# Per-layer delay between the aggregation matmuls and the vector engine's accumulator adds

A Trainium2 kernel in raw Bass, reviewed for correctness before it was run.

## The reference

~~~python
import numpy as np
import jax
import jax.numpy as jnp
def _softmax(x, axis=-1):
    return jax.nn.softmax(x, axis=axis)
def _gelu(x):
    return jax.nn.gelu(x, approximate=True)
def _silu(x):
    return jax.nn.silu(x)
def _sigmoid(x):
    return jax.nn.sigmoid(x)
def _layernorm(x, axis=-1, eps=1e-05):
    m = jnp.mean(x, axis=axis, keepdims=True)
    v = jnp.var(x, axis=axis, keepdims=True)
    return (x - m) / jnp.sqrt(v + eps)
def _scatter_add(tgt, idx, src, axis=0):
    return tgt.at[idx].add(src)
def _segment_sum(src, seg, n):
    return jax.ops.segment_sum(src, seg, n)
kernel_name = 'mk_gnn_ffn_d2_gnn_r16_515367'
def setup_inputs(seed: int=0):
    np.random.seed(seed)
    _w = jnp.asarray
    def _rec_inputs():
        import jax
        import jax.numpy as jnp
        _gk = jax.random.key(seed)
        x = -0.0003929 + 0.9999 * jax.random.normal(jax.random.fold_in(_gk, 1), (6250, 256), jnp.float32)
        src = jax.random.randint(jax.random.fold_in(_gk, 2), (100000,), 0, 6250, jnp.int32)
        dst = jax.random.randint(jax.random.fold_in(_gk, 3), (100000,), 0, 6250, jnp.int32)
        _o = jnp.argsort(dst, stable=True)
        src = src[_o]
        dst = dst[_o]
        edge_weight = jax.random.uniform(jax.random.fold_in(_gk, 13), (100000,), jnp.float32, 0.0, 0.999999)
        return (x, src, dst, edge_weight)
    x, src, dst, edge_weight = _rec_inputs()
    def _L0_gnn_setup():
        import jax, jax.numpy as jnp
        import numpy as np
        N_NODES = 4096
        N_EDGES = 65536
        HEADS = 4
        HEAD_DIM = 64
        DIM = 256
        BN_EPS = 1e-05
        key = jax.random.key(seed)
        k1, k2, k3, k4 = jax.random.split(key, 4)
        features = jax.random.normal(k1, (N_NODES, DIM), dtype=jnp.float32)
        src = jax.random.randint(k2, (N_EDGES,), 0, N_NODES, dtype=jnp.int64)
        dst = jax.random.randint(k3, (N_EDGES,), 0, N_NODES, dtype=jnp.int64)
        W_src = jax.random.normal(k4, (DIM, HEADS * HEAD_DIM), dtype=jnp.float32) * (1.0 / np.sqrt(DIM))
        gamma = jnp.ones((DIM,), dtype=jnp.float32)
        beta = jnp.zeros((DIM,), dtype=jnp.float32)
        return {'features': features, 'src': src, 'dst': dst, 'W_src': W_src, 'gamma': gamma, 'beta': beta}
    _L0_gnn_all = _L0_gnn_setup()
    _L0_gnn_in = {k: v for k, v in _L0_gnn_all.items() if k in ('W_src', 'gamma', 'beta')}
    del _L0_gnn_all
    def _L0_ffn_setup():
        import jax, jax.numpy as jnp
        import numpy as np
        C = 256
        HID = 1024
        E = 8
        TEMP = 1.0
        key = jax.random.key(seed)
        ks = jax.random.split(key, 7)
        x = jax.random.normal(ks[0], (8, 1024, C), dtype=jnp.float32)
        W1 = jax.random.normal(ks[1], (C, HID), dtype=jnp.float32) * 0.02
        b1 = jnp.zeros((HID,), dtype=jnp.float32)
        Wg = jax.random.normal(ks[2], (HID, E), dtype=jnp.float32) * 0.02
        bg = jnp.zeros((E,), dtype=jnp.float32)
        Wd = jax.random.normal(ks[3], (E, HID, C), dtype=jnp.float32) * 0.02
        bd = jnp.zeros((E, C), dtype=jnp.float32)
        return {'x': x, 'W1': W1, 'b1': b1, 'Wg': Wg, 'bg': bg, 'Wd': Wd, 'bd': bd}
    _L0_ffn_all = _L0_ffn_setup()
    _L0_ffn_in = {k: v for k, v in _L0_ffn_all.items() if k in ('W1', 'b1', 'Wg', 'bg', 'Wd', 'bd')}
    del _L0_ffn_all
    def _L1_gnn_setup():
        import jax, jax.numpy as jnp
        import numpy as np
        N_NODES = 6250
        N_EDGES = 100000
        D = 256
        key = jax.random.key(seed)
        ks = jax.random.split(key, 8)
        h6_all = jax.random.normal(ks[0], (N_NODES, D), dtype=jnp.float32)
        edge_index = jax.random.randint(ks[1], (2, N_EDGES), 0, N_NODES, dtype=jnp.int64)
        edge_weight = jax.random.uniform(ks[2], (N_EDGES,), dtype=jnp.float32)
        s = 1.0 / np.sqrt(D)
        W = jax.random.normal(ks[3], (D, D), dtype=jnp.float32) * s
        b = jnp.zeros((D,), dtype=jnp.float32)
        W1 = jax.random.normal(ks[4], (D, D), dtype=jnp.float32) * s
        b1 = jnp.zeros((D,), dtype=jnp.float32)
        W2 = jax.random.normal(ks[5], (D, D), dtype=jnp.float32) * s
        b2 = jnp.zeros((D,), dtype=jnp.float32)
        return {'h6_all': h6_all, 'edge_index': edge_index, 'edge_weight': edge_weight, 'W': W, 'b': b, 'W1': W1, 'b1': b1, 'W2': W2, 'b2': b2}
    _L1_gnn_all = _L1_gnn_setup()
    _L1_gnn_in = {k: v for k, v in _L1_gnn_all.items() if k in ('W', 'b', 'W1', 'b1', 'W2', 'b2')}
    del _L1_gnn_all
    def _L1_ffn_setup():
        import jax, jax.numpy as jnp
        import numpy as np
        D_MODEL = 256
        EXPERT_DIM = 512
        NUM_EXPERTS = 8
        TOP_K = 2
        SEQ_LEN = 128
        BATCH = 2
        key = jax.random.key(seed)
        ks = jax.random.split(key, 8)
        s = 0.02
        x = jax.random.normal(ks[0], (SEQ_LEN, BATCH, D_MODEL), dtype=jnp.float32)
        Wg = jax.random.normal(ks[1], (D_MODEL, NUM_EXPERTS), dtype=jnp.float32) * s
        bg = jax.random.normal(ks[2], (NUM_EXPERTS,), dtype=jnp.float32) * s
        bias = jnp.zeros((NUM_EXPERTS,), dtype=jnp.float32)
        W1 = jax.random.normal(ks[3], (NUM_EXPERTS, D_MODEL, EXPERT_DIM), dtype=jnp.float32) * s
        b1 = jax.random.normal(ks[4], (NUM_EXPERTS, EXPERT_DIM), dtype=jnp.float32) * s
        W2 = jax.random.normal(ks[5], (NUM_EXPERTS, EXPERT_DIM, D_MODEL), dtype=jnp.float32) * s
        b2 = jax.random.normal(ks[6], (NUM_EXPERTS, D_MODEL), dtype=jnp.float32) * s
        return {'x': x, 'Wg': Wg, 'bg': bg, 'bias': bias, 'W1': W1, 'b1': b1, 'W2': W2, 'b2': b2}
    _L1_ffn_all = _L1_ffn_setup()
    _L1_ffn_in = {k: v for k, v in _L1_ffn_all.items() if k in ('Wg', 'bg', 'bias', 'W1', 'b1', 'W2', 'b2')}
    del _L1_ffn_all
    return {'x': x, 'src': src, 'dst': dst, 'edge_weight': edge_weight, 'L0_gnn_W_src': _L0_gnn_in['W_src'], 'L0_gnn_gamma': _L0_gnn_in['gamma'], 'L0_gnn_beta': _L0_gnn_in['beta'], 'L0_ffn_W1': _L0_ffn_in['W1'], 'L0_ffn_b1': _L0_ffn_in['b1'], 'L0_ffn_Wg': _L0_ffn_in['Wg'], 'L0_ffn_bg': _L0_ffn_in['bg'], 'L0_ffn_Wd': _L0_ffn_in['Wd'], 'L0_ffn_bd': _L0_ffn_in['bd'], 'L1_gnn_W': _L1_gnn_in['W'], 'L1_gnn_b': _L1_gnn_in['b'], 'L1_gnn_W1': _L1_gnn_in['W1'], 'L1_gnn_b1': _L1_gnn_in['b1'], 'L1_gnn_W2': _L1_gnn_in['W2'], 'L1_gnn_b2': _L1_gnn_in['b2'], 'L1_ffn_Wg': _L1_ffn_in['Wg'], 'L1_ffn_bg': _L1_ffn_in['bg'], 'L1_ffn_bias': _L1_ffn_in['bias'], 'L1_ffn_W1': _L1_ffn_in['W1'], 'L1_ffn_b1': _L1_ffn_in['b1'], 'L1_ffn_W2': _L1_ffn_in['W2'], 'L1_ffn_b2': _L1_ffn_in['b2']}
def reference(x, src, dst, edge_weight, L0_gnn_W_src, L0_gnn_gamma, L0_gnn_beta, L0_ffn_W1, L0_ffn_b1, L0_ffn_Wg, L0_ffn_bg, L0_ffn_Wd, L0_ffn_bd, L1_gnn_W, L1_gnn_b, L1_gnn_W1, L1_gnn_b1, L1_gnn_W2, L1_gnn_b2, L1_ffn_Wg, L1_ffn_bg, L1_ffn_bias, L1_ffn_W1, L1_ffn_b1, L1_ffn_W2, L1_ffn_b2):
    import jax
    import jax.numpy as jnp
    def _L0_gnn_ref(features, src, dst, W_src, gamma, beta):
        import jax, jax.numpy as jnp
        import numpy as np
        N_NODES = 4096
        N_EDGES = 65536
        HEADS = 4
        HEAD_DIM = 64
        DIM = 256
        BN_EPS = 1e-05
        n = features.shape[0]
        feat_src = (features @ W_src).reshape(n, HEADS, HEAD_DIM)
        msgs = feat_src[src]
        sums = jax.ops.segment_sum(msgs, dst, num_segments=n)
        deg = jax.ops.segment_sum(jnp.ones((msgs.shape[0],), dtype=features.dtype), dst, num_segments=n)
        rst = sums / jnp.maximum(deg, 1.0)[:, None, None]
        rst = rst + features.reshape(n, HEADS, HEAD_DIM)
        x = rst.reshape(n, DIM)
        mean = jnp.mean(x, axis=0)
        var = jnp.mean(jnp.square(x - mean), axis=0)
        x = (x - mean) * jax.lax.rsqrt(var + BN_EPS) * gamma + beta
        return jax.nn.relu(x)
    def _L0_ffn_ref(x, W1, b1, Wg, bg, Wd, bd):
        import jax, jax.numpy as jnp
        import numpy as np
        C = 256
        HID = 1024
        E = 8
        TEMP = 1.0
        orig_shape = x.shape
        xf = x.reshape(-1, orig_shape[-1])
        H = jax.nn.gelu(xf @ W1 + b1, approximate=False)
        probs = jax.nn.softmax((H @ Wg + bg) / TEMP, axis=-1)
        assign = jnp.argmax(probs, axis=-1)
        out = jnp.zeros_like(xf)
        for e in range(Wd.shape[0]):
            y = H @ Wd[e] + bd[e]
            sel = (assign == e)[:, None]
            out = out + jnp.where(sel, probs[:, e:e + 1] * y, 0.0)
        return out.reshape(orig_shape)
    def _L1_gnn_ref(h6_all, edge_index, edge_weight, W, b, W1, b1, W2, b2):
        import jax, jax.numpy as jnp
        import numpy as np
        N_NODES = 6250
        N_EDGES = 100000
        D = 256
        N = h6_all.shape[0]
        row, col = (edge_index[0], edge_index[1])
        sl = jnp.arange(N, dtype=edge_index.dtype)
        row_sl = jnp.concatenate([row, sl])
        col_sl = jnp.concatenate([col, sl])
        ew_sl = jnp.concatenate([edge_weight, jnp.ones((N,), dtype=edge_weight.dtype)])
        deg = jax.ops.segment_sum(ew_sl, row_sl, num_segments=N)
        dinv = jnp.where(deg > 0, jax.lax.rsqrt(deg), 0.0)
        norm = dinv[row_sl] * ew_sl * dinv[col_sl]
        xw = h6_all @ W
        msgs = xw[col_sl] * norm[:, None]
        h7 = jax.ops.segment_sum(msgs, row_sl, num_segments=N) + b
        h = jax.nn.relu(h7 @ W1 + b1)
        out = h @ W2 + b2
        return out
    def _L1_ffn_ref(x, Wg, bg, bias, W1, b1, W2, b2):
        import jax, jax.numpy as jnp
        import numpy as np
        D_MODEL = 256
        EXPERT_DIM = 512
        NUM_EXPERTS = 8
        TOP_K = 2
        SEQ_LEN = 128
        BATCH = 2
        x_flat = x.reshape(-1, D_MODEL)
        gate_logits = x_flat @ Wg + bg + bias
        topk_vals, topk_idx = jax.lax.top_k(gate_logits, TOP_K)
        topk_w = jax.nn.softmax(topk_vals, axis=-1)
        combine = (jax.nn.one_hot(topk_idx, NUM_EXPERTS, dtype=x.dtype) * topk_w[..., None]).sum(axis=1)
        h = jax.nn.relu(jnp.einsum('td,edh->teh', x_flat, W1) + b1)
        y = jnp.einsum('teh,ehd->ted', h, W2) + b2
        out = jnp.einsum('ted,te->td', y, combine)
        return out.reshape(x.shape)
    edge_index = jnp.stack([src, dst])
    x = x + _L0_gnn_ref(_layernorm(x, axis=-1), src, dst, L0_gnn_W_src, L0_gnn_gamma, L0_gnn_beta)
    x = x + _L0_ffn_ref(_layernorm(x, axis=-1)[None], L0_ffn_W1, L0_ffn_b1, L0_ffn_Wg, L0_ffn_bg, L0_ffn_Wd, L0_ffn_bd)[0]
    x = x + _L1_gnn_ref(_layernorm(x, axis=-1), edge_index, edge_weight, L1_gnn_W, L1_gnn_b, L1_gnn_W1, L1_gnn_b1, L1_gnn_W2, L1_gnn_b2)
    x = x + _L1_ffn_ref(_layernorm(x, axis=-1)[None], L1_ffn_Wg, L1_ffn_bg, L1_ffn_bias, L1_ffn_W1, L1_ffn_b1, L1_ffn_W2, L1_ffn_b2)[0]
    return x
_drawn_inputs = setup_inputs
def setup_inputs(seed=0):
    import zlib
    import numpy as np
    out = dict(_drawn_inputs(seed))
    spreads = {'L0_gnn_gamma': (1.0, 0.2),
     'L0_gnn_beta': (0.0, 0.1),
     'L0_ffn_b1': (0.0, 0.8),
     'L0_ffn_bg': (0.0, 0.562),
     'L0_ffn_bd': (0.0, 0.776),
     'L1_gnn_b': (0.0, 0.27),
     'L1_gnn_b1': (0.0, 0.32),
     'L1_gnn_b2': (0.0, 0.1),
     'L1_ffn_bias': (0.0, 0.403)}
    factors = {'L0_ffn_W1': 3.948,
     'L0_ffn_Wg': 4.243,
     'L0_ffn_Wd': 4.691,
     'L1_ffn_bg': 16.631,
     'L1_ffn_b1': 34.746,
     'L1_ffn_b2': 6.228}
    for name, (base, spread) in spreads.items():
        noise = np.random.default_rng([zlib.crc32(name.encode()), seed]).standard_normal(out[name].shape)
        drawn = base * np.exp(spread * noise) if base else spread * noise
        out[name] = jnp.asarray(drawn.astype(out[name].dtype))
    for name, factor in factors.items():
        out[name] = (out[name] * factor).astype(out[name].dtype)
    return out
~~~

## The kernel before

This version passed the check below.

Parts that the change does not touch are left out, as marked.

~~~python
import numpy as np
import concourse.bass as bass
from concourse import mybir
from concourse.bass import IndirectOffsetOnAxis, ds
F32 = mybir.dt.float32
I32 = mybir.dt.int32
U16 = mybir.dt.uint16
U32 = mybir.dt.uint32
BF16 = mybir.dt.bfloat16
ALU = mybir.AluOpType
ACT = mybir.ActivationFunctionType
AX = mybir.AxisListType
ENG = mybir.EngineType
P = 128
N = 6250
D = 256
T = -(-N // P)
LAST = N - (T - 1) * P
KD = D // P
NE = 100000
CH = -(-NE // P)
EC = CH
EL = NE - (P - 1) * EC
ITEMS = CH + T - 1
IJ = -(-ITEMS // P)
AW = D + 1
REC = 2
# ... lines 28 to 33 left out
RB = 8
RBATCHES = -(-T // RB)
LN_EPS = 1e-5
BN_EPS = 1e-5
GC = 4
GB = 4
GW1 = GB * GC
NGRP = -(-EC // GW1)
TG = 17
ROUNDS = [(a, min(TG, NGRP - a)) for a in range(0, NGRP, TG)]
BATCHES = -(-EC // GC)
LO = 64
HOTS = 8
COUNT_EVERY = 3
SUMS_AT = COUNT_EVERY * T + 3
PLACES_AT, ROUND = 17, T + GW1
CHUNKS = [(a, min(10, NGRP - a)) for a in range(0, NGRP, 10)]
CASTS = [("first", r) for r in range(len(ROUNDS))] + [("rows", c) for c in range(len(CHUNKS))]
CASTS_AT = [10, 30, 50, 70, 84, 98, 112, 126]
SLOW, SLOW_AT, SLOW_EVERY = 0, 366, 6
RING = 12
RING = 12
G7 = 7
G2 = 2
HALVES = 33
MARGIN = 9
STEP = 2
HEADS = -(-T // G2)
HIGH, LOW = 7, 8
DIGITS = 16
ECP = -(-EC // DIGITS) * DIGITS
COLS = DIGITS * HIGH
class Steps:
    def __init__(self, nc, engine, name):
        self.engine = engine
        self.done = nc.alloc_semaphore(name)
# ... lines 70 to 74 left out
def build(nc, x, src, dst, edge_weight, g0_w, g0_gamma, g0_beta, f0_w1, f0_b1, f0_wg, f0_bg, f0_wd,
# ... lines 76 to 85 left out
    def small(name, n, dt=F32):
        return nc.alloc_sbuf_tensor(name, [P, n], dt)
# ... lines 88 to 91 left out
    X = nc.alloc_sbuf_tensor("x_rows", [P, T, D], F32)
    XN = nc.alloc_sbuf_tensor("normed", [P, T * D], F32)
    XNt = XN[:, :].rearrange("p (t d) -> p t d", d=D)
    C = nc.alloc_sbuf_tensor("acc_or_weights", [P, E0 * KH0 * D], F32)
    R = nc.alloc_sbuf_tensor("ring_or_weights", [P, 4096], F32)
    rec_space = nc.alloc_sbuf_tensor("edge_records_by_src", [P, 3 * EC], F32)[:, :]
    rec1 = rec_space[:, 0:2 * EC].rearrange("p (e r) -> p e r", r=2)
    row_at = rec_space[:, 2 * EC:2 * EC + NGRP].bitcast(I32)
    posr = nc.alloc_sbuf_tensor("edge_positions", [P, EC], F32)
# ... lines 101 to 108 left out
    mv = nc.alloc_sbuf_tensor("mean_var", [P, T, 2], F32)
    rstd = small("rstd", T)
    deg = small("node_degree", T)
    stats = nc.alloc_sbuf_tensor("bn_stats_ring", [P, 4, 6], F32)
# ... lines 113 to 125 left out
    bank = [nc.alloc_psum_tensor(f"bank{k}", [P, 512], F32) for k in range(8)]
    def scratch_dram(name, shape):
        return nc.dram_tensor(name, shape, F32, kind="Internal").ap()
    rec_d = scratch_dram("edges_by_dst", (CH * P, REC))
    item_d = scratch_dram("items_by_src", ((IJ * P + 1) * P, 2))
    ZERO_W = (IJ * P + 1) * 2
# ... lines 132 to 247 left out
    GATE_COLS = 4
# ... lines 249 to 254 left out
    NG = 6
# ... lines 256 to 278 left out
    GROUPS = T // G7
# ... lines 280 to 284 left out
    NX = 6
# ... lines 286 to 306 left out
    def ring_loads(l, k):
        return l * len(range(k, ITEMS, RING)) + (len(range(k % NG, SLOTS0, NG)) if l and k < 2 * NG else 0)
    lo_done, hi_done, deg_done, neg_lo_made, lo_abs = sem("lo_done"), sem("hi_done"), sem("deg_done"), sem("neg_lo_made"), sem("lo_abs")
    agg1_ready, placed1, first_done = sem("ones_columns_set"), sem("placed1"), sem("first_layer_summed")
# ... lines 311 to 342 left out
    X_LOADS = (1, 1, 2)
    def hid_stores(k):
        return X_LOADS[k] + len(range(k, T, 3))
    TOKEN_STORES = GROUPS + 1
# ... lines 347 to 350 left out
    EVEN = 112
# ... lines 352 to 357 left out
    EDGES = 48
    X_PARTS = ((0, G7), (G7, 3 * G7), (3 * G7, T - 1))
# ... lines 360 to 469 left out
        g.affine_select(out=ones_last[:, :], in_=ones[:, :], compare_op=ALU.is_gt, fill=0.0, base=LAST,
                        pattern=[[0, P]], channel_multiplier=-1)
        for h in range(HIGH):
            if h:
                g.wait_ge(same_set, h)
            g.affine_select(out=same_col, in_=same_col, compare_op=ALU.not_equal, fill=1.0, base=-h * DIGITS,
                            pattern=[[0, LOW], [-1, DIGITS]], channel_multiplier=1).then_inc(same_set, 1)
        g.affine_select(out=row_digit, in_=row_digit, compare_op=ALU.is_gt, fill=0.0, base=1,
                        pattern=[[-DIGITS, HIGH]], channel_multiplier=1).then_inc(consts_made, 1)
        g.wait_ge(consts_made, 1)
        g.affine_select(out=row_digit, in_=row_digit, compare_op=ALU.is_gt, fill=0.0, base=DIGITS,
                        pattern=[[DIGITS, HIGH]], channel_multiplier=-1)
        g.affine_select(out=ident[:, :], in_=ident[:, :], compare_op=ALU.not_equal, fill=1.0, base=0,
                        pattern=[[-1, P]], channel_multiplier=1).then_inc(consts_made, 1)
        g.wait_ge(fall_known, 2)
        g.iota(pos_e, pattern=[[1, EC]], base=NE - EL, channel_multiplier=0,
               allow_small_or_imprecise_dtypes=True).then_inc(ready0, 1)
        g.wait_ge(ready0, 1)
        g.wait_ge(records_made, 2)
        is_unordered = reg_values(ENG.Pool, unordered[0:1, 0:1], P)[0]
        with g.If(is_unordered > 0):
            g.wait_ge(placed0, 1)
            for c in range(EC):
                if c >= 1:
                    g.wait_ge(ordered0, 16 * c)
                g.indirect_dma_start(rec_d, IndirectOffsetOnAxis(ap=idx0[0:P, c:c + 1], axis=0),
                                     rec0[0:P, c, :], None).then_inc(ordered0, 16)
            g.wait_ge(ordered0, 16 * EC)
        with g.Else():
            g.dma_start(rec_d.rearrange("(p e) r -> p (e r)", e=EC),
                        rec0.rearrange("p e r -> p (e r)")).then_inc(records_copied, 16)
            g.wait_ge(records_copied, 16)
    bn = {"n": 0, "groups": 0}
    def norm_stats(a, b):
        at = {}
        for t in range(a, b + 1):
            if t < b:
                if bn["n"] >= 4:
                    v.wait_ge(bn_used, bn["n"] - 3)
                v.bn_stats(stats[:, bn["n"] % 4, :], X[:, t, :]).then_inc(bn_made, 1)
                at[t] = bn["n"]
                bn["n"] += 1
            if t > a:
                v.wait_ge(bn_made, at[t - 1] + 1)
                v.bn_aggr(mv[:, t - 1, :], stats[:, at[t - 1] % 4, :]).then_inc(bn_used, 1)
        v.wait_ge(bn_used, bn["n"])
        v.tensor_scalar(rstd[:, a:b], mv[:, a:b, 1], LN_EPS, None, ALU.add).then_inc(var_ready, 1)
        bn["groups"] += 1
        return bn["groups"]
    def norm_root(group, a, b):
        s.wait_ge(var_ready, group)
        s.activation(rstd[:, a:b], rstd[:, a:b], ACT.Sqrt).then_inc(rooted, 1)
    def norm_finish(group, a, b, scale=None, to_shift=False):
        v.wait_ge(rooted, group)
        vs.then(v.reciprocal(rstd[:, a:b], rstd[:, a:b]))
        if scale is not None:
            vs.then(v.tensor_tensor(rstd[:, a:b], rstd[:, a:b], scale[:, a:b], ALU.mult))
        if to_shift:
            v.scalar_tensor_tensor(shift[:, a:b], mv[:, a:b, 0], -1.0, rstd[:, a:b], ALU.mult,
                                   ALU.mult).then_inc(shift_ready, 1)
    def norm_apply(t, to):
        return v.tensor_scalar(to, X[:, t, :], mv[:, t, 0:1], rstd[:, t:t + 1], ALU.subtract, ALU.mult)
    def find_items_vector():
        item_plus_one = row_id[:, 0:IJ]
        vs.then(v.tensor_tensor(i_int, incl[:, :], tot[:, :], ALU.subtract))
        vs.then(v.tensor_scalar(i_int, i_int, 7, None, ALU.arith_shift_right))
        vs.then(v.tensor_copy(i_first, i_int))
        vs.then(v.tensor_scalar(i_int, incl[:, :], float(P - 1), None, ALU.add))
        vs.then(v.tensor_scalar(i_int, i_int, 7, None, ALU.arith_shift_right))
        vs.then(v.tensor_tensor(kcount, i_int, i_first, ALU.subtract))
        vs.then(v.scalar_tensor_tensor(kcount, tot[:, :], 0.0, kcount, ALU.is_gt, ALU.mult))
        vs.then(v.tensor_tensor_scan(i_end, ones[:, 0:T], kcount, 0.0, ALU.mult, ALU.add))
        vs.then(v.tensor_tensor(i_shift, i_first, i_end, ALU.subtract))
        vs.then(v.tensor_tensor(i_shift, i_shift, kcount, ALU.add))
        vs.then(v.tensor_tensor(find_tmp, i_end.unsqueeze(1).broadcast_to([P, IJ, T]),
                                item_plus_one.unsqueeze(2).broadcast_to([P, IJ, T]), ALU.is_lt))
        vs.then(v.tensor_reduce(ti, find_tmp, AX.X, ALU.add))
        vs.then(v.tensor_tensor(find_tmp, iota[:, 0:T].unsqueeze(1).broadcast_to([P, IJ, T]),
                                ti.unsqueeze(2).broadcast_to([P, IJ, T]), ALU.is_equal))
        vs.then(v.tensor_tensor(find_tmp, find_tmp, i_shift.unsqueeze(1).broadcast_to([P, IJ, T]), ALU.mult))
        vs.then(v.tensor_reduce(cf, find_tmp, AX.X, ALU.add))
        vs.then(v.scalar_tensor_tensor(cf, cf, -1.0, item_plus_one, ALU.add, ALU.add))
        v.tensor_scalar(ci, cf, float(CH - 1), 0.0, ALU.min, ALU.max).then_inc(runs_known, 1)
        v.wait_ge(runs_known, 1)
        vs.then(v.tensor_scalar(tb, ti, float(P), None, ALU.mult))
        v.tensor_scalar(cf, ti, float(T - 1), float(AW), ALU.min, ALU.mult).then_inc(cf_ready, 1)
        find_items_done(0)
    def find_items_begun():
        vs.then(v.tensor_copy(i_end2, incl[:, :]))
        vs.then(v.tensor_scalar(i_int2.bitcast(F32), iota[:, 0:T], HALVES / 2, float(HALVES // 2 + MARGIN),
                                ALU.mult, ALU.add))
        vs.then(v.tensor_tensor(i_int2.bitcast(F32), i_end2, i_int2.bitcast(F32), ALU.is_gt))
        v.tensor_reduce(late[:, :], i_int2.bitcast(F32), AX.X, ALU.max).then_inc(late_known, 1)
        v.wait_ge(late_known, 1)
        vs.then(v.tensor_tensor(find2, i_end2.unsqueeze(1).broadcast_to([P, IJ, T]),
                                row_id[:, 0:IJ].unsqueeze(2).broadcast_to([P, IJ, T]), ALU.is_lt))
        vs.then(v.tensor_reduce(ti2, find2, AX.X, ALU.add))
        v.tensor_scalar(cf2, ti2, float(T), float(AW), ALU.min, ALU.mult).then_inc(cf_ready, 1)
    def find_items_done(k):
        v.wait_ge(cf_turned, k + 1)
        vs.then(v.tensor_copy(toff[0:IJ, :], bank[7][0:IJ, 0:P]))
    def find_items_tensor(k):
        m.wait_ge(cf_ready, k + 1)
        m.transpose(bank[7][0:IJ, 0:P], (cf, cf2)[k], ident[:, :]).then_inc(cf_turned, 1)
    def gather_runs():
        g.wait_ge(runs_known, 1)
        by_run = rec_d.rearrange("(c e) r -> c (e r)", e=P)
        for j in range(IJ):
            g.indirect_dma_start(view(R, j * P * REC * 4, P * REC), None, by_run,
                                 IndirectOffsetOnAxis(ap=ci[:, j:j + 1], axis=0)).then_inc(runs_in, 16)
    FIELDS = (1, 0)
    def take_items_vector():
        v.wait_ge(runs_in, 16 * IJ)
        v.tensor_tensor(runs[:, :, :, 0], runs[:, :, :, 0], tb.unsqueeze(2).broadcast_to([P, IJ, P]),
                        ALU.subtract).then_inc(local_made, 1)
        for n, f in enumerate(FIELDS):
            v.wait_ge(turned, n + 1)
            for j in range(0, IJ, 4):
                cols = slice(j * P, min(IJ, j + 4) * P)
                read = bank[4 + 2 * n + j // 4][:, 0:cols.stop - cols.start]
                if f == 0:
                    v.tensor_copy(dloc[:, cols], read).then_inc(fields_out_v, 1)
                else:
                    v.tensor_scalar(gidx[:, cols], read, float(T * P - 1), None, ALU.min).then_inc(fields_out_v, 1)
        v.wait_ge(fields_out_v, 4)
    def take_items_tensor():
        m.wait_ge(runs_in, 16 * IJ)
        for n, f in enumerate(FIELDS):
            if f == 0:
                m.wait_ge(local_made, 1)
            for j in range(IJ):
                last = m.transpose(bank[4 + 2 * n + j // 4][:, j % 4 * P:(j % 4 + 1) * P], runs[:, j, :, f], ident[:, :])
            last.then_inc(turned, 1)
    def load_records_sync():
        rec = item_d[0:IJ * P * P, :].rearrange("(j p e) r -> p j (e r)", p=P, e=P)
        y.dma_start(view(R, 0, IJ * P * 2).rearrange("p (j w) -> p j w", j=IJ), rec).then_inc(records_in, 16)
    def take_records_tensor(f):
        m.wait_ge(records_in, 16)
        if f == 0:
            m.wait_ge(late_known, 1)
        else:
            m.wait_ge(fields_out_v, 6)
        for j in range(IJ):
            last = m.transpose(bank[6 + j // 4][:, j % 4 * P:(j % 4 + 1) * P], runs2[:, j, :, f], ident[:, :])
        last.then_inc(turned, 1)
    def take_weights_scalar():
        s.wait_ge(turned, 4)
        for j in range(0, IJ, 4):
            cols = slice(j * P, min(IJ, j + 4) * P)
            s.activation(wt[:, cols], bank[6 + j // 4][:, 0:cols.stop - cols.start],
                         ACT.Copy).then_inc(fields_out_s, 1)
    def take_records_vector():
        v.wait_ge(turned, 3)
        for j in range(0, IJ, 4):
            cols = slice(j * P, min(IJ, j + 4) * P)
            v.tensor_copy(gidx[:, cols], bank[6 + j // 4][:, 0:cols.stop - cols.start]).then_inc(fields_out_v, 1)
        v.wait_ge(fields_out_v, 6)
        vs.then(v.tensor_scalar(local_int, gidx[:, :], P - 1, None, ALU.bitwise_and))
        v.tensor_scalar(gidx[:, :], gidx[:, :], 7, 1, ALU.arith_shift_right, ALU.logical_shift_left).then_inc(fields_out_v, 1)
        v.tensor_copy(dloc[:, :], local_int).then_inc(fields_out_v, 1)
        v.wait_ge(fields_out_v, 8)
    def one_hots(b):
        n = min(HOTS, ITEMS - b * HOTS)
        if b >= 2:
            v.wait_ge(sum_made, (b - 1) * HOTS)
        at = b % 2 * HOTS
        v.tensor_tensor(hot1[:, at:at + n, :], iota[:, :].unsqueeze(1).broadcast_to([P, n, P]),
                        dloc[:, b * HOTS:b * HOTS + n].unsqueeze(2).broadcast_to([P, n, P]),
                        ALU.is_equal).then_inc(hots_in, 1)
    def one_hot(i):
        if i >= 4:
            v.wait_ge(sum_made, ITEMS + i - 3)
        v.tensor_scalar(onehot[:, i % 4, :], iota[:, :], dloc[:, i:i + 1], wt[:, i:i + 1],
                        ALU.is_equal, ALU.mult).then_inc(hot_made, 1)
    def add_sums(l, i, width, nbank, regs):
        v.wait_ge(sum_made, l * ITEMS + i + 1)
        if i:
            v.wait_ge(added, l * ITEMS + i)
        into = view(C, 0, (T + l) * AW)[:, ds(regs[i // 8][i % 8], width)]
        v.tensor_tensor(into, bank[i % nbank][:, 0:width], into, ALU.add).then_inc(added, 1)
    def aggregate_vector(l, width, nbank, beside):
        if l:
            one_hot(0)
            one_hot(1)
        else:
            one_hots(0)
        regs = {}
        def read_offsets(k):
            i = k * 8
            regs[k] = reg_values(ENG.DVE, toff[i // P:i // P + 1, i % P:i % P + min(8, ITEMS - i)], (T - 1 + l) * AW)
        read_offsets(0)
        for i in range(ITEMS):
            if l and i + 2 < ITEMS:
                one_hot(i + 2)
            if not l and i % HOTS == 1 and (i // HOTS + 1) * HOTS < ITEMS:
                one_hots(i // HOTS + 1)
            if i % 8 == 1 and (i // 8 + 1) * 8 < ITEMS:
                read_offsets(i // 8 + 1)
            beside(i)
            if i:
                add_sums(l, i - 1, width, nbank, regs)
        add_sums(l, ITEMS - 1, width, nbank, regs)
        v.wait_ge(added, l * ITEMS + ITEMS)
    def aggregate_tensor(l, width, nbank, beside):
        for i in range(ITEMS):
            if l:
                m.wait_ge(hot_made, i + 1)
                hot = onehot[:, i % 4, :]
            else:
                m.wait_ge(hots_in, i // HOTS + 1)
                hot = hot1[:, i % (2 * HOTS), :]
            m.wait_ge(ring_in[i % RING], 16 * (ring_loads(l, i % RING) + i // RING + 1))
            if i >= nbank:
                m.wait_ge(added, l * ITEMS + i - nbank + 1)
            m.matmul(bank[i % nbank][:, 0:width], lhsT=hot,
                     rhs=ring[:, i % RING, 0:width], start=True, stop=True).then_inc(sum_made, 1)
            beside(i)
    def aggregate_gpsimd(l, table, beside):
        g.wait_ge(fields_out_v, (2, 7)[l])
        g.wait_ge(turned, (2, 4)[l])
        if l:
            wait_scattered_rows(g)
        else:
            g.wait_ge(table_written, 16 * GROUPS)
        for i in range(ITEMS):
            if i >= RING and i % 4 == 0:
                g.wait_ge(sum_made, l * ITEMS + min(ITEMS, i + 4) - RING)
            g.indirect_dma_start(ring[:, i % RING, 0:D], None, table,
                                 IndirectOffsetOnAxis(ap=gidx[:, i:i + 1], axis=0)).then_inc(ring_in[i % RING], 16)
            beside(i)
    def tile_hots(b):
        n = min(HOTS, EC - b * HOTS)
        cols = slice(b * HOTS, b * HOTS + n)
        if b >= 2:
            v.wait_ge(deg_done, (b - 1) * HOTS // 2)
        hot = tile_hot[:, b % 2, 0:n, :]
        vs.then(v.tensor_tensor(hot, iota[:, 0:T].unsqueeze(1).broadcast_to([P, n, T]),
                                kt1[:, cols].unsqueeze(2).broadcast_to([P, n, T]), ALU.is_equal))
        v.tensor_tensor(hot, hot, rec1[:, cols, 1].unsqueeze(2).broadcast_to([P, n, T]), ALU.mult).then_inc(hi_done, 1)
    def count_sources(t):
        vs.then(v.tensor_scalar(mask_e, kt1, float(t), None, ALU.is_equal))
        v.tensor_reduce(own[:, t, :], mask_e.rearrange("p (g e) -> p g e", e=GW1), AX.X, ALU.add).then_inc(counted, 1)
    def tile_total_tensor(t):
        m.wait_ge(counted, 4 + t)
        last = m.matmul(bank[6][0:NGRP, t:t + 1], lhsT=own[:, t, :], rhs=ones[:, 0:1], start=True, stop=True)
        if t == T - 1:
            last.then_inc(ends_summed, 1)
    def totals_vector():
        v.wait_ge(ends_summed, 4)
        v.tensor_copy(total, bank[6][0:NGRP, 0:T]).then_inc(counted, 1)
    def group_sums_tensor():
        m.wait_ge(counted, 4 + T)
        m.matmul(bank[6][:, 64:64 + T], lhsT=ones[0:NGRP, :], rhs=total, start=True, stop=True)
        m.matmul(bank[6][0:NGRP, 128:128 + T], lhsT=tri[0:NGRP, 0:NGRP], rhs=total, start=True, stop=True).then_inc(ends_summed, 1)
    def tiles_in_bank(ng):
        return 512 // ng
    def tile_starts():
        v.wait_ge(ends_summed, 5)
        vs.then(v.tensor_copy(tot[:, :], bank[6][:, 64:64 + T]))
        vs.then(v.tensor_scalar(whole[:, 0:T], tot[:, :], float(P - 1), None, ALU.add))
        vs.then(v.tensor_scalar(whole[:, 0:T], whole[:, 0:T], 7, None, ALU.arith_shift_right))
        vs.then(v.tensor_copy(tot[:, :], whole[:, 0:T]))
        vs.then(v.tensor_tensor_scan(incl[:, :], ones[:, 0:T], tot[:, :], 0.0, ALU.mult, ALU.add))
        vs.then(v.tensor_tensor(tile_start, incl[:, :], tot[:, :], ALU.subtract))
        vs.then(v.tensor_scalar(tile_start, tile_start, float(P), None, ALU.mult))
    def first_rows():
        vs.then(v.tensor_tensor(first, bank[6][0:NGRP, 128:128 + T], tile_start[0:NGRP], ALU.add))
        vs.then(v.tensor_copy(whole_g, first))
        vs.then(v.tensor_scalar(whole_g, whole_g, 6, None, ALU.arith_shift_right))
        vs.then(v.tensor_copy(first_row, whole_g))
    def count_rows():
        vs.then(v.scalar_tensor_tensor(whole_g, first, -1.0, total, ALU.add, ALU.add))
        vs.then(v.tensor_scalar(whole_g, whole_g, 6, None, ALU.arith_shift_right))
        vs.then(v.tensor_copy(rows, whole_g))
        vs.then(v.scalar_tensor_tensor(rows, rows, 1.0, first_row, ALU.add, ALU.subtract))
        vs.then(v.scalar_tensor_tensor(rows, total, 0.0, rows, ALU.is_gt, ALU.mult))
    def rows_in_group():
        vs.then(v.tensor_tensor_scan(row0, rows, rows, 0.0, ALU.add, ALU.max))
        vs.then(v.tensor_tensor(row0, row0, rows, ALU.subtract))
        vs.then(v.tensor_tensor(gap, first_row, row0, ALU.subtract))
        v.tensor_copy(gap_rise[:, 0:1], gap[:, 0:1])
        v.tensor_tensor(gap_rise[:, 1:T], gap[:, 1:T], gap[:, 0:T - 1], ALU.subtract)
        vs.then(v.scalar_tensor_tensor(base, gap, -float(LO), first, ALU.mult, ALU.add))
    def beside_zeros(to, numbers, a, n, by_tile):
        own_group = ident[0:NGRP, a:a + n]
        if by_tile:
            return v.tensor_tensor(tg(to, n), numbers.unsqueeze(2).broadcast_to([NGRP, T, n]),
                                   own_group.unsqueeze(1).broadcast_to([NGRP, T, n]), ALU.mult)
        return v.tensor_tensor(gt(to, n), numbers.unsqueeze(1).broadcast_to([NGRP, n, T]),
                               own_group.unsqueeze(2).broadcast_to([NGRP, n, T]), ALU.mult)
    def set_cast(q):
        kind, k = CASTS[q]
        if q:
            v.wait_ge(cast_made, q)
        if kind == "first":
            g0, ng = ROUNDS[k]
            beside_zeros(beside[0], base, g0, ng, True).then_inc(cast_set, 1)
        else:
            a, n = CHUNKS[k]
            beside_zeros(beside[0], row0, a, n, False)
            beside_zeros(beside[1], gap_rise, a, n, False).then_inc(cast_set, 1)
        v.wait_ge(cast_set, q + 1)
    def cast_tensor(q):
        kind, k = CASTS[q]
        m.wait_ge(cast_set, q + 1)
        if q:
            m.wait_ge(cast_read, q)
        if kind == "first":
            g0, ng = ROUNDS[k]
            a = tiles_in_bank(ng)
            for to, t0, t1 in ((bank[5], 0, a), (bank[6], a, T)):
                w = (t1 - t0) * ng
                m.matmul(to[:, 0:w], lhsT=ones[0:NGRP, :], rhs=beside[0][:, t0 * ng:t1 * ng], start=True, stop=False)
                last = m.matmul(to[:, 0:w], lhsT=tri[:, :], rhs=own[:, t0:t1, g0:g0 + ng], start=False, stop=True)
        else:
            w = CHUNKS[k][1] * T
            m.matmul(bank[5][:, 0:w], lhsT=ones[0:NGRP, :], rhs=beside[0][:, 0:w], start=True, stop=True)
            last = m.matmul(bank[6][:, 0:w], lhsT=ones[0:NGRP, :], rhs=beside[1][:, 0:w], start=True, stop=True)
        last.then_inc(cast_made, 1)
    def first_places_scalar(r):
        g0, ng = ROUNDS[r]
        a = tiles_in_bank(ng) * ng
        s.wait_ge(cast_made, r + 1)
        s.activation(first_at[r][:, 0:a], bank[5][:, 0:a], ACT.Copy)
        s.activation(first_at[r][:, a:T * ng], bank[6][:, 0:T * ng - a], ACT.Copy).then_inc(cast_read, 1)
    def rows_by_partition(q):
        a, n = CHUNKS[CASTS[q][1]]
        v.wait_ge(cast_made, q + 1)
        vs.then(v.tensor_scalar(hit[:, 0:n * T], bank[5][:, 0:n * T], row_id[:, 0:1], None, ALU.is_lt))
        vs.then(v.tensor_tensor(hit[:, 0:n * T], bank[6][:, 0:n * T], hit[:, 0:n * T], ALU.mult))
        v.tensor_reduce(row_shift[:, a:a + n], gt(hit, n), AX.X, ALU.add).then_inc(cast_read, 1)
        if a + n == NGRP:
            v.wait_ge(cast_read, len(CASTS))
            v.scalar_tensor_tensor(row_at, row_shift, -1.0, row_id[:, 0:1].broadcast_to([P, NGRP]), ALU.add,
                                   ALU.add).then_inc(placed1, 1)
    def by_group(a, ng):
        return a[:, 0:ng * GW1].rearrange("p (g e) -> p g e", e=GW1)
    def mask_of(ng, t):
        return mask_e[:, t % 2 * TG * GW1:t % 2 * TG * GW1 + ng * GW1]
    def tiles_up_to(r, t):
        g0, ng = ROUNDS[r]
        s.wait_ge(mask_used, r * (T + 1) + max(0, T - 2 - t))
        if t == T - 1:
            s.wait_ge(counted, 3 + T)
        s.activation(mask_of(ng, t), kt1[:, g0 * GW1:(g0 + ng) * GW1], ACT.Relu, bias=iota[:, t + 1:t + 2],
                     scale=-1.0).then_inc(mask_made, 1)
    def place_by_src(r, t):
        g0, ng = ROUNDS[r]
        if t < T - 1:
            v.wait_ge(mask_used, r * (T + 1) + T - 1 - t)
        v.wait_ge(mask_made, r * T + T - t)
        v.copy_predicated(by_group(pos_r, ng), by_group(mask_of(ng, t).bitcast(U16), ng),
                          tg(first_at[r], ng)[:, t, :].unsqueeze(2).broadcast_to([P, ng, GW1])).then_inc(mask_used, 1)
    def rank_in_group(g0, ng, k):
        near = kt1[:, g0 * GW1:(g0 + ng) * GW1].rearrange("p (g e) -> p g e", e=GW1)
        same = by_group(mask_e, ng)[:, :, 0:GW1 - k]
        late_part = by_group(pos_r, ng)[:, :, k:GW1]
        vs.then(v.tensor_tensor(same, near[:, :, k:GW1], near[:, :, 0:GW1 - k], ALU.is_equal))
        vs.then(v.tensor_tensor(late_part, late_part, same, ALU.add))
    def places_known(r):
        g0, ng = ROUNDS[r]
        n = min(EC - g0 * GW1, ng * GW1)
        cols = slice(g0 * GW1, g0 * GW1 + n)
        vs.then(v.tensor_copy(whole_r[:, 0:n], pos_r[:, 0:n]))
        vs.then(v.tensor_scalar(whole_r[:, 0:n], whole_r[:, 0:n], 6, None, ALU.arith_shift_right))
        vs.then(v.tensor_copy(row_f[:, 0:n], whole_r[:, 0:n]))
        v.tensor_copy(row_of[:, cols], row_f[:, 0:n])
        v.scalar_tensor_tensor(lane_of[:, cols], row_f[:, 0:n], -float(LO), pos_r[:, 0:n], ALU.mult, ALU.add).then_inc(mask_used, 1)
        v.wait_ge(mask_used, (r + 1) * (T + 1))
    def batch_at(b):
        return SLOW_AT + (SLOW_EVERY * b if b < SLOW else SLOW_EVERY * SLOW + (b - SLOW) * 23 // 10)
    def batch_columns(b):
        return slice(b * GC, min(EC, (b + 1) * GC))
    def batches_due(i):
        return [b for b in range(BATCHES) if batch_at(b) == i]
    def group_ends_due(i):
        return [n for n in range(NGRP) if batch_at(min(BATCHES, (n + 1) * GB) - 1) == i]
    def group_bank(n):
        return bank[4 + (n % 2 if n * GB >= SLOW else 0)]
    def spread_rows(b):
        cols = batch_columns(b)
        n = cols.stop - cols.start
# ... lines 852 to 1091 left out
    def first_scalar():
# ... lines 1093 to 1098 left out
        s.wait_ge(neg_lo_made, 1)
        for i in range(ITEMS):
            beside_first_scalar(i)
    def first_tensor():
# ... lines 1103 to 1520 left out
    def slot_loads(i):
        return 16 * (len(range(i % NG, ITEMS, RING)) + i // NG + 1)
    def token_loads(i):
        return 16 * (len(range(NG + i % NG, ITEMS, RING)) + i // NG + 1)
    def gather_hidden(i):
        if i < SLOTS0:
# ... lines 1527 to 1548 left out
    FIND_AT, FIELDS_AT, WEIGHTS_AT = 8, 16, 24
    ZERO_S = 8192
    def moe0_vector():
        regs = {}
        for i in range(SLOTS0 + 1):
            if i < SLOTS0:
                if i % 4 == 0:
                    regs[i // 4] = reg_values(ENG.DVE, texp[0:1, i:i + 4], 7 * KH0 * D)
                v.wait_ge(e_tr, 2 * i + 2)
                if i >= 2:
# ... lines 1559 to 1561 left out
            if u >= 0:
                finish_slot(u, regs[u // 4][u % 4])
            if i == FIND_AT:
                find_items_begun()
# ... lines 1566 to 1598 left out
    def moe0_tensor():
        m.wait_ge(wd_in, 16 * E0)
        m.wait_ge(routed, 2)
        regs = {}
        for i in range(SLOTS0 + 1):
            if i < SLOTS0:
                if i % 4 == 0:
                    regs[i // 4] = reg_values(ENG.PE, texp[0:1, i:i + 4], 7 * KH0 * D)
                m.wait_ge(ring_in[i % NG], slot_loads(i))
                for half in range(2):
# ... lines 1609 to 1619 left out
            if u >= 0:
# ... lines 1621 to 1624 left out
                for c in range(KH0):
                    last = m.matmul(bank[4 + u % 2][:, 0:D], lhsT=ht0[:, u % 2, c * P:(c + 1) * P],
                                    rhs=wd[:, ds(regs[u // 4][u % 4] + c * D, D)], start=c == 0, stop=c == KH0 - 1)
                last.then_inc(e_mm, 1)
    def wait_scattered_rows(q):
# ... lines 1630 to 1645 left out
    GW = 16 * 9
    def when_late(gi, n):
        return ITEMS + 5 * gi + n
    def when_on_time(gi, n):
        return HALVES * min(T, G2 * (gi + 1)) // 2 + MARGIN + 1 + STEP * n
# ... lines 1651 to 1654 left out
    def second_vector(when):
        start_n, start_groups = bn["n"], bn["groups"]
        group = {}
        def heads(i):
# ... lines 1659 to 1709 left out
            for gi in due(when, 0, i):
                a, n = pairs[gi]
                if i:
                    v.wait_ge(added, ITEMS + min(i - 1, ITEMS))
                v.wait_ge(pair_in[gi % 3], 32 * (gi // 3 + 1))
                v.tensor_tensor(acc[:, a:a + n, 0:D], acc[:, a:a + n, 0:D], own_rows[:, gi % 3, 0:n, :],
# ... lines 1716 to 1727 left out
        aggregate_vector(1, D, 2, beside)
        for i in range(ITEMS, head_ends(when)):
            heads(i)
        ends = bn["n"], bn["groups"]
# ... lines 1732 to 1767 left out
    def second_tensor(when):
# ... lines 1769 to 1824 left out
        aggregate_tensor(1, D, 2, heads)
        for i in range(ITEMS, head_ends(when)):
            heads(i)
    PART = KD * HID1
# ... lines 1829 to 1880 left out
    def ffn1_sync():
        y.wait_ge(best_done, 2 * HEADS)
        y.wait_ge(g_mm, HEADS)
        y.wait_ge(g_in, HEADS)
        y.wait_ge(added, ITEMS + ITEMS)
        for k in range(2 * E1):
            if sums_under(k) == HEADS:
                load_part(k)
        y.dma_start(b2e, f1_b2.rearrange("e d -> (e d)").partition_broadcast(P)).then_inc(ew_in, 16)
    EW = 16 * (2 * E1 + 2)
    def ffn1_vector():
# ... lines 1892 to 1897 left out
        v.wait_ge(ew_in, EW)
        regs = {}
        for i in range(SLOTS1 + 1):
            if i < SLOTS1:
                if i % 4 == 0:
                    regs[i // 4] = reg_values(ENG.DVE, texp[0:1, i:i + min(4, SLOTS1 - i)], 7 * KD * HID1)
                v.wait_ge(h_made, 2 * T + i + 1)
                if i >= 2:
                    v.wait_ge(ht_s, T + i - 1)
                v.tensor_tensor(h1[:, i % 2, :].rearrange("p (c n) -> p c n", n=P),
                                bank[2 + i % 2][:, :].rearrange("p (c n) -> p c n", n=P),
                                b1c[:, ds(regs[i // 4][i % 4] // (KD * P), KH1)].unsqueeze(2).broadcast_to([P, KH1, P]),
                                ALU.add).then_inc(biased, 1)
            u = i - 1
            if u >= 0:
# ... lines 1913 to 1915 left out
                v.tensor_tensor(ys1[:, u % 4, :], bank[5 + u % 2][:, 0:D],
                                b2e[:, ds(regs[u // 4][u % 4] // KH1, D)], ALU.add).then_inc(e_y, 1)
            second_choices_vector(i)
            if u >= 0:
# ... lines 1920 to 1940 left out
    def second_choices_tensor(i):
# ... lines 1942 to 1945 left out
        if i == 30:
            route_turn(2)
    def hold_weights(i, regs):
        if i < SLOTS1:
            if i == SLOTS0:
                s.wait_ge(routed, 6)
            if i % 4 == 0:
                regs[i // 4] = reg_values(ENG.Activation, texp[0:1, i:i + min(4, SLOTS1 - i)], 7 * KD * HID1)
            if i >= 2:
                s.wait_ge(h_made, 2 * T + i - 1)
            s.activation(w1s[:, i % 2, :], w1e[:, ds(regs[i // 4][i % 4], KD * HID1)], ACT.Copy).then_inc(e_ht_s, 1)
    def ffn1_scalar():
        regs = {}
        s.wait_ge(ew_in, EW)
        s.wait_ge(routed, 4)
        normed_rows_stored(s)
        hold_weights(0, regs)
        for i in range(SLOTS1 + 2):
            if i < SLOTS1:
# ... lines 1965 to 1969 left out
            if u >= 0:
# ... lines 1971 to 1973 left out
                s.activation(h1t[:, u % 2, :], h1[:, u % 2, :], ACT.Relu).then_inc(ht_s, 1)
            hold_weights(i + 1, regs)
    def ffn1_tensor():
        route_tensor(1)
        m.wait_ge(ew_in, EW)
        m.wait_ge(routed, 4)
        regs = {}
        slot_rows_transposed(0)
        for i in range(SLOTS1 + 1):
# ... lines 1983 to 1986 left out
            if i < SLOTS1 and i % 4 == 0:
                regs[i // 4] = reg_values(ENG.PE, texp[0:1, i:i + min(4, SLOTS1 - i)], 7 * KD * HID1)
            u = i - 1
            if i < SLOTS1:
# ... lines 1991 to 2000 left out
            if u >= 0:
# ... lines 2002 to 2004 left out
                for c in range(KH1):
                    last = m.matmul(bank[5 + u % 2][:, 0:D], lhsT=h1t[:, u % 2, c * P:(c + 1) * P],
                                    rhs=w2e[:, ds(regs[u // 4][u % 4] + c * D, D)], start=c == 0, stop=c == KH1 - 1)
                last.then_inc(e_mm, 1)
    def slot_rows_transposed(i):
# ... lines 2010 to 2094 left out
_INS = ["x", "src", "dst", "edge_weight", "L0_gnn_W_src", "L0_gnn_gamma", "L0_gnn_beta", "L0_ffn_W1", "L0_ffn_b1",
# ... lines 2096 to 2098 left out
def kernel(**inputs):
# ... lines 2100 to 2103 left out
    for name in _INS:
        a = np.ascontiguousarray(inputs[name])
        arrays[f"in_{name}"] = a
        args.append(nc.dram_tensor(f"in_{name}", a.shape, mybir.dt.from_np(a.dtype), kind="ExternalInput").ap())
    args.append(nc.dram_tensor("out_rows", (N, D), F32, kind="ExternalOutput").ap())
# ... lines 2109 to 2112 left out
~~~

## The change

Each aggregation item is a one-hot matmul into a rotating PSUM bank, followed by a vector add into the accumulator tile that the item's offset register selects. The change makes the distance between a vector trip and the item it adds a parameter: three trips in the first layer, one in the second. A longer distance lets the vector engine run its side work (edge counting, placement, row spreading) without waiting on the newest matmul, while the other PSUM banks absorb the delay. The adds still outstanding are drained after the loop.

~~~diff
--- before.py
+++ after.py
@@ -646,9 +646,11 @@
         if i:
             v.wait_ge(added, l * ITEMS + i)
         into = view(C, 0, (T + l) * AW)[:, ds(regs[i // 8][i % 8], width)]
         v.tensor_tensor(into, bank[i % nbank][:, 0:width], into, ALU.add).then_inc(added, 1)
+    FIRST_LAG, SECOND_LAG = 3, 1
     def aggregate_vector(l, width, nbank, beside):
+        lag = (FIRST_LAG, SECOND_LAG)[l]
         if l:
             one_hot(0)
             one_hot(1)
         else:
@@ -665,11 +667,12 @@
                 one_hots(i // HOTS + 1)
             if i % 8 == 1 and (i // 8 + 1) * 8 < ITEMS:
                 read_offsets(i // 8 + 1)
             beside(i)
-            if i:
-                add_sums(l, i - 1, width, nbank, regs)
-        add_sums(l, ITEMS - 1, width, nbank, regs)
+            if i >= lag:
+                add_sums(l, i - lag, width, nbank, regs)
+        for i in range(ITEMS - lag, ITEMS):
+            add_sums(l, i, width, nbank, regs)
         v.wait_ge(added, l * ITEMS + ITEMS)
     def aggregate_tensor(l, width, nbank, beside):
         for i in range(ITEMS):
             if l:
~~~

## The check

The check is the build for the chip, then a run in the instruction-level simulator with its race detector on. The run must end, and the outputs must be finite and agree with the reference within bounds. The ways it can end:

A. it passes
B. a data race: two accesses to the same memory (SBUF, PSUM or DRAM) that nothing orders, a PSUM bank conflict among them
C. a semaphore race: a wait that different increments can meet, or an increment or clear that is not ordered with a wait and can change what the wait sees
D. deadlock or hang: instructions wait on each other for ever, whether the build finds the cycle, the simulator stops, or the run times out
E. NaN or inf turns up in an output or on the way
F. wrong values: finite, but they differ from the reference by more than the check allows
G. a read of memory that was never written or still holds another tile's data, or an access out of bounds
H. the build refuses the kernel: no space, an operand or instruction that the hardware rules do not allow, or a check of the builder such as low-precision accumulation
I. the chip stops the program with an error

## The review, before the run

**Coverage and counts.** `ITEMS = 782 + 49 - 1 = 830`. With lag 3, trips 3..829 add items 0..826, and `range(ITEMS - lag, ITEMS)` adds 827..829. That makes 830 adds, in order, once each. `added` still reaches `l * ITEMS + ITEMS`, so later waits on the total hold. With lag 1 the second layer emits the same sequence as before. That matters because its side work waits `added >= ITEMS + min(i - 1, ITEMS)` inside trip `i`.

**PSUM banks.** Matmul `i` waits `added >= i - nbank + 1`, and the add waits `sum_made >= i + 1`. Reuse of a bank is therefore ordered whatever the lag. The first-layer call is not shown, but side work uses banks 4 to 7 (`bank[4 + n % 2]`, banks 5 and 6 for casts), so `nbank` is very probably 4.

**Deadlock in the main chain.** At the start of trip `i` the vector engine has issued adds up to item `i-4`, so `added` reaches `i-3`. With four banks, matmul `j` may run while `j-3 <= i-3`, that is up to `j = i`.
- `add_sums(i-3)` needs only `sum_made >= i-2`: safe.
- `one_hots(i//8+1)`, at `i % 8 == 1`, needs `sum_made >= i-1`: safe, and reachable even with two banks.
- Inside their loop the Pool gathers wait only on `sum_made`, at a distance set by `RING` = 12, and gain no cycle.

**Deadlock through side work.** A tensor `beside(j)` that waits for vector side work gets more room, since the vector engine may now run further ahead.

The opposite direction tightens. While the vector engine waits in `beside(i)`, the tensor engine can reach `beside(i)`; before the change it could reach `beside(i+2)`. A vector wait on tensor work placed one or two trips later would now hang. Candidates include `totals_vector`, `tile_starts`, `rows_by_partition` and `spread_rows`. Their trip tables are partly left out. The visible spacing (casts 14 to 20 trips apart, batches about 2.3 trips apart) suggests consumers sit at the producer's trip or later.

**Offset registers.** At trip `8k+1`, `read_offsets(k+1)` runs while items `8k-2` and `8k-1` still need `regs[k-1]`. Values from three groups are now live at once: 2 + 8 + 8 = 18, where two groups sufficed before. If `reg_values` gives fresh values with allocation by lifetime, this is fine. If it rotates two fixed sets, two items in eight would be added at wrong offsets. The dictionary keyed by group suggests fresh values, but the body of `reg_values` is not shown.

**Same-engine order.** Each add waits for the previous add, so in steady state the vector side work gets the same incidental ordering as before. Start-up differs: the first add moves from trip 1 to trip 3, and the first wait on `added` from trip 2 to trip 4. `count_sources` rewrites `mask_e` with no explicit wait after the previous `tensor_reduce` read it. If its first two calls fall at trips 0 and 3, or 1 and 4, the incidental wait between them is gone. This is a write after a read on one in-order engine, which is probably accepted.

**One-hots and ring.** `hot1` reuse is guarded by `sum_made >= (b - 1) * HOTS`. Ring slots are guarded by `sum_made` on the Pool side. Neither guard depends on the add.

**Accumulator.** `v.wait_ge(added, l * ITEMS + i)` serialises read-modify-writes that may hit the same tile. Add order is unchanged, so the numerics are identical. No new memory is read and no shape changes.

**Semaphores.** `added` is incremented only by the vector engine, in order. No wait value changes.

**Least trusted place.** The lifetime of `regs[k-1]` across `read_offsets(k+1)`, and next to it the two trips of tensor slack lost by the first layer's side work.

Chances: A 66%, B 9%, C 2%, D 11%, E 0.5%, F 7%, G 1%, H 3%, I 0.5%.

Forecast: A.

## The result

The version failed with a data race.

~~~text
RaceCondition: Single-core race (core 0)
WRITE(acc_or_weights) without proper synchronization with prior op READ(acc_or_weights) which is DVE instruction #204, but this WRITE is only synchronized with DVE instructions through #203.
Prior Instruction I-1664 : DVE TensorReduce wait:S[vector_step_done]>=40 out=[dt.float32@normed_set+2832:[[12544, 128], [1, 49]]] in=[dt.bfloat16@acc_or_weights_set+25986:[[32768, 128], [16, 49], [1, 16]]] op=AluOpType.add axis=AxisListType.X  update:S[counted]++1
Current Instruction I-1683 : DVE TensorScalarPtr out=[dt.bfloat16@acc_or_weights_set+25986:[[32768, 128], [1, 784]]] in=[dt.bfloat16@acc_or_weights_set+25186:[[32768, 128], [1, 784]], 1] op0=AluOpType.is_equal reverse0=False op1=AluOpType.bypass reverse1=False apply_transpose=False is_tensor_scalar_addr=False is_scalar_tensor_tensor=False is_tensor_tensor_scan=False negate_second_output=False  update:S[vector_step_done]++1
~~~

## The repair

A later version passed the same check. Against the failing version:

~~~diff
--- before.py
+++ after.py
@@ -704,18 +704,19 @@
         n = min(HOTS, EC - b * HOTS)
         cols = slice(b * HOTS, b * HOTS + n)
         if b >= 2:
             v.wait_ge(deg_done, (b - 1) * HOTS // 2)
         hot = tile_hot[:, b % 2, 0:n, :]
         vs.then(v.tensor_tensor(hot, iota[:, 0:T].unsqueeze(1).broadcast_to([P, n, T]),
                                 kt1[:, cols].unsqueeze(2).broadcast_to([P, n, T]), ALU.is_equal))
         v.tensor_tensor(hot, hot, rec1[:, cols, 1].unsqueeze(2).broadcast_to([P, n, T]), ALU.mult).then_inc(hi_done, 1)
     def count_sources(t):
+        v.wait_ge(counted, 3 + t)
         vs.then(v.tensor_scalar(mask_e, kt1, float(t), None, ALU.is_equal))
         v.tensor_reduce(own[:, t, :], mask_e.rearrange("p (g e) -> p g e", e=GW1), AX.X, ALU.add).then_inc(counted, 1)
     def tile_total_tensor(t):
         m.wait_ge(counted, 4 + t)
         last = m.matmul(bank[6][0:NGRP, t:t + 1], lhsT=own[:, t, :], rhs=ones[:, 0:1], start=True, stop=True)
         if t == T - 1:
             last.then_inc(ends_summed, 1)
     def totals_vector():
         v.wait_ge(ends_summed, 4)
~~~

## Why

**The two accesses.** The message names two vector engine instructions.
- The `TensorReduce` reads bf16 data at `acc_or_weights_set+25986` as 49 groups of 16 and increments `counted`. That is the second line of `count_sources`, which reads `mask_e`.
- The `TensorScalarPtr` writes 784 elements at the same address with `is_equal` and increments `vector_step_done`. That is the first line of `count_sources` in a later call.

The pair is a write after a read of `mask_e`.

**Where the order is missing.** Inside one call, `vs.then` orders the compare before the reduce: the reduce carries `wait:S[vector_step_done]>=40`. Nothing in the failing `count_sources` waits for the previous call's reduce. The writer prints no wait of its own. The engine is known to have finished only through #203, and the reduce is #204.

**What ordered it before.** `add_sums` did so by accident. Its line `v.wait_ge(added, l * ITEMS + i)`, for `i` of 1 or more, waits for the previous add. An add issued after a reduce and then waited for covers that reduce too, because the detector reckons by "DVE instructions through" a number.

With `COUNT_EVERY = 3`, take counting calls three trips apart, the first at trip c, and `beside(i)` running before the add of its trip.
- Old code: add 0 is issued at trip 1 and waited for at trip 2. For c = 0 or c = 1 the add follows the reduce, and the wait falls before trip c + 3.
- New code, lag 3: add 0 is issued at trip 3, after `beside(3)`. The first wait on `added` is in add 1 at trip 4, after `beside(4)`. Calls at trips 0 and 3, or at 1 and 4, have no such wait between them.
- For c = 2, add 0 at trip 3 is waited for at trip 4, before trip 5.
- For c of 3 or more, trip c issues add c - 3 after the reduce, and trip c + 1 waits for it.

Only the start-up trips lose the order.

**The repair.** It is one line, `v.wait_ge(counted, 3 + t)`, at the head of `count_sources(t)`. `tile_total_tensor(t)` waits `counted` at `4 + t` for reduce `t`, so the count stands at 3 before reduce 0. The value `3 + t` is therefore reached when reduce `t - 1` has finished, which is the reader in question. For `t = 0` the wait asks only for the three earlier increments.

This is a cure. The compare now waits for the completion of the read whose bytes it overwrites, whatever the lag. The repair diff leaves `FIRST_LAG, SECOND_LAG = 3, 1` and the drain loop as they were. The lag was thus not wrong in itself: it took away an ordering that `count_sources` had borrowed. The passing run with the same lag also shows that bank reuse, the offset registers and the tensor engine's side work stand under this check.

**Not settled.** The message gives no trip, so whether the calls fall at 0 and 3 or at 1 and 4 is open. It does give `t`: the writer's second input prints as `1`, which is the `float(t)` of the compare, so the writer is the call with `t` = 1 and the reader is the reduce of call 0, the first two calls. The instructions behind the first three increments of `counted` are not identified either. Going back to a first-layer lag of 1 would restore the incidental order, since the version before passed, but would leave the dependence hidden.

## On a chip

Harm on a chip looks unlikely, though no chip run is shown: the Trainium skill's page "TensorE: Matmul & The Clock Gate" calls the vector engine's queue strict FIFO, and for either start-up pair the code puts another vector instruction between the two (`one_hots(1)` at trip 1, or add 0 at trip 3). The stale data measured in "VectorE: DVE Perf Modes" is for reads after writes, and that page also says a following instruction that is not held may start early, so this write after a read is not proved safe.

## The review in hindsight

The review found the cause and chose another letter. It said that `count_sources` rewrites `mask_e` with no explicit wait after the previous `tensor_reduce`, and it worked out the trips at which the incidental wait disappears, "trips 0 and 3, or 1 and 4".

The step that went wrong is "This is a write after a read on one in-order engine, which is probably accepted." It assumed that the detector treats program order on one engine as ordering.

The code pointed the other way. `norm_stats` guards its ring with `v.wait_ge(bn_used, bn["n"] - 3)` before `v.bn_stats` rewrites a slot that `v.bn_aggr` has read. Both are vector instructions, so that wait exists only for a write after a read on one engine. `add_sums` likewise waits for the previous add on its own engine. In a kernel that pays for such waits, a reuse without one deserved the forecast.

The review also put D (11%) above B (9%) and named the offset registers as the least trusted place. The repaired version passed with the same lags, so neither was the fault.

## What to carry to other kernels

When a change moves a wait or shifts it to a later trip, list every pair of accesses that the wait ordered, including pairs of unrelated side work on the same engine. Check the first trips separately: a loop whose steady state is ordered can lose that order while its pipeline fills. Under this detector, program order on the vector engine does not order a write after a read, so a scratch buffer that is used again on that engine needs a wait that covers its last reader, or an explicit drain.
